# Reordering the last query-head pair against the first score chunks, with a new SBUF layout for the softmax-phase buffers

A Trainium2 kernel in raw Bass, reviewed for correctness before it was run.

## The reference

~~~python
import numpy as np
import jax
import jax.numpy as jnp
def _softmax(x, axis=-1):
    return jax.nn.softmax(x, axis=axis)
def _gelu(x):
    return jax.nn.gelu(x, approximate=True)
def _silu(x):
    return jax.nn.silu(x)
def _sigmoid(x):
    return jax.nn.sigmoid(x)
def _layernorm(x, axis=-1, eps=1e-05):
    m = jnp.mean(x, axis=axis, keepdims=True)
    v = jnp.var(x, axis=axis, keepdims=True)
    return (x - m) / jnp.sqrt(v + eps)
def _scatter_add(tgt, idx, src, axis=0):
    return tgt.at[idx].add(src)
def _segment_sum(src, seg, n):
    return jax.ops.segment_sum(src, seg, n)
kernel_name = 'mk_perceiver_d1_seqx_r4_8da7d9'
def setup_inputs(seed: int=0):
    np.random.seed(seed)
    _w = jnp.asarray
    def _rec_inputs():
        import jax
        import jax.numpy as jnp
        _rk = jax.random.key(seed)
        x = -0.0002928 + 1 * jax.random.normal(jax.random.fold_in(_rk, 1), (2, 256, 512), jnp.float32)
        _lenS = 256 - jax.random.randint(jax.random.fold_in(_rk, 7), (2,), 0, max(1, 256 // 4) + 1, jnp.int32)
        _lenS2 = 4096 - jax.random.randint(jax.random.fold_in(_rk, 8), (2,), 0, max(1, 4096 // 4) + 1, jnp.int32)
        _ctx_512P = jax.random.normal(jax.random.fold_in(_rk, 11), (2, 16, 128), jnp.float32)
        _ctx_512c = jax.random.dirichlet(jax.random.fold_in(_rk, 511), 0.3 * jnp.ones((16,), jnp.float32), (2, 4096))
        _ctx_512t = jnp.einsum('bsk,bkd->bsd', _ctx_512c, _ctx_512P)
        _ctx_512t = _ctx_512t * jax.lax.rsqrt(jnp.mean(jnp.square(_ctx_512t)) + 1e-12) * 0.953939
        ctx_512 = 0.000227908 + 0.99994 * (_ctx_512t + 0.3 * jax.random.normal(jax.random.fold_in(_rk, 611), (2, 4096, 128), jnp.float32))
        return (x, ctx_512)
    x, ctx_512 = _rec_inputs()
    def _L0_xattn_setup():
        import jax, jax.numpy as jnp
        import numpy as np
        B, S, L = (2, 256, 256)
        DIM_Q, H, K, D_C, D_CQ, R = (512, 16, 128, 128, 384, 64)
        def _rope_tables(length, dim):
            inv = 1.0 / 10000.0 ** (jnp.arange(0, dim, 2, dtype=jnp.float32) / dim)
            f = jnp.arange(length, dtype=jnp.float32)[:, None] * inv[None, :]
            sin = jnp.repeat(jnp.sin(f), 2, axis=-1)
            cos = jnp.repeat(jnp.cos(f), 2, axis=-1)
            return (sin, cos)
        def _rotate_half(x):
            half = x.shape[-1] // 2
            return jnp.concatenate([-x[..., half:], x[..., :half]], axis=-1)
        def _apply_rope(x, sin, cos):
            return x * cos + _rotate_half(x) * sin
        key = jax.random.key(seed)
        ks = jax.random.split(key, 8)
        return {'hidden_q': jax.random.normal(ks[0], (B, S, DIM_Q), jnp.float32), 'kv_c': jax.random.normal(ks[1], (B, L, D_C), jnp.float32), 'Wq': jax.random.normal(ks[2], (H * K, DIM_Q), jnp.float32) / np.sqrt(DIM_Q).astype(np.float32), 'w_kc_q': jax.random.normal(ks[3], (H, K, D_CQ), jnp.float32) / np.sqrt(K).astype(np.float32), 'w_kc_kv': jax.random.normal(ks[4], (H, K, D_C), jnp.float32) / np.sqrt(K).astype(np.float32), 'W_qr': jax.random.normal(ks[5], (H, D_CQ, R), jnp.float32) / np.float32(np.sqrt(D_CQ) * np.sqrt(R)), 'W_kr': jax.random.normal(ks[6], (H, D_C, R), jnp.float32) / np.sqrt(D_C).astype(np.float32), 'Wo': jax.random.normal(ks[7], (DIM_Q, H * K), jnp.float32) / np.sqrt(H * K).astype(np.float32)}
    _L0_xattn_all = _L0_xattn_setup()
    _L0_xattn_in = {k: v for k, v in _L0_xattn_all.items() if k in ('Wq', 'w_kc_q', 'w_kc_kv', 'W_qr', 'W_kr', 'Wo')}
    del _L0_xattn_all
    def _L0_attn_setup():
        import jax, jax.numpy as jnp
        import numpy as np
        B, N, D = (4, 1024, 512)
        H = 16
        KH = 16
        DK = D // H
        key = jax.random.key(seed)
        kx, kq, kk, kv, ko = jax.random.split(key, 5)
        s = 1.0 / np.sqrt(D).astype(np.float32)
        return {'x': jax.random.normal(kx, (B, N, D), jnp.float32), 'Wq': jax.random.normal(kq, (D, D), jnp.float32) * s, 'Wk': jax.random.normal(kk, (D, D), jnp.float32) * s, 'Wv': jax.random.normal(kv, (D, D), jnp.float32) * s, 'Wo': jax.random.normal(ko, (D, D), jnp.float32) * s}
    _L0_attn_all = _L0_attn_setup()
    _L0_attn_in = {k: v for k, v in _L0_attn_all.items() if k in ('Wq', 'Wk', 'Wv', 'Wo')}
    del _L0_attn_all
    def _L0_ffn_setup():
        import jax, jax.numpy as jnp
        import numpy as np
        DIM = 512
        HID = 1408
        ZERO_POINT = 128.0
        def _qlinear(x, wq, scale):
            W = (wq.astype(jnp.float32) - ZERO_POINT) * scale[:, None]
            return jnp.einsum('bsd,hd->bsh', x, W)
        key = jax.random.key(seed)
        ks = jax.random.split(key, 7)
        B, S = (4, 512)
        sg = jax.random.uniform(ks[1], (HID,)) * (0.02 / np.sqrt(DIM)) + 0.0001
        su = jax.random.uniform(ks[3], (HID,)) * (0.02 / np.sqrt(DIM)) + 0.0001
        sd = jax.random.uniform(ks[5], (DIM,)) * (0.02 / np.sqrt(HID)) + 0.0001
        return {'x': jax.random.normal(ks[0], (B, S, DIM), dtype=jnp.float32), 'wq_gate': jax.random.randint(ks[2], (HID, DIM), 0, 64, dtype=jnp.int32), 's_gate': sg, 'wq_up': jax.random.randint(ks[4], (HID, DIM), 0, 64, dtype=jnp.int32), 's_up': su, 'wq_down': jax.random.randint(ks[6], (DIM, HID), 0, 64, dtype=jnp.int32), 's_down': sd}
    _L0_ffn_all = _L0_ffn_setup()
    _L0_ffn_in = {k: v for k, v in _L0_ffn_all.items() if k in ('wq_gate', 's_gate', 'wq_up', 's_up', 'wq_down', 's_down')}
    del _L0_ffn_all
    return {'x': x, 'ctx_512': ctx_512, 'L0_xattn_Wq': _L0_xattn_in['Wq'], 'L0_xattn_w_kc_q': _L0_xattn_in['w_kc_q'], 'L0_xattn_w_kc_kv': _L0_xattn_in['w_kc_kv'], 'L0_xattn_W_qr': _L0_xattn_in['W_qr'], 'L0_xattn_W_kr': _L0_xattn_in['W_kr'], 'L0_xattn_Wo': _L0_xattn_in['Wo'], 'L0_attn_Wq': _L0_attn_in['Wq'], 'L0_attn_Wk': _L0_attn_in['Wk'], 'L0_attn_Wv': _L0_attn_in['Wv'], 'L0_attn_Wo': _L0_attn_in['Wo'], 'L0_ffn_wq_gate': _L0_ffn_in['wq_gate'], 'L0_ffn_s_gate': _L0_ffn_in['s_gate'], 'L0_ffn_wq_up': _L0_ffn_in['wq_up'], 'L0_ffn_s_up': _L0_ffn_in['s_up'], 'L0_ffn_wq_down': _L0_ffn_in['wq_down'], 'L0_ffn_s_down': _L0_ffn_in['s_down']}
def reference(x, ctx_512, L0_xattn_Wq, L0_xattn_w_kc_q, L0_xattn_w_kc_kv, L0_xattn_W_qr, L0_xattn_W_kr, L0_xattn_Wo, L0_attn_Wq, L0_attn_Wk, L0_attn_Wv, L0_attn_Wo, L0_ffn_wq_gate, L0_ffn_s_gate, L0_ffn_wq_up, L0_ffn_s_up, L0_ffn_wq_down, L0_ffn_s_down):
    import jax
    import jax.numpy as jnp
    def _L0_xattn_ref(hidden_q, kv_c, Wq, w_kc_q, w_kc_kv, W_qr, W_kr, Wo):
        import jax, jax.numpy as jnp
        import numpy as np
        B, S, L = (2, 256, 256)
        DIM_Q, H, K, D_C, D_CQ, R = (512, 16, 128, 128, 384, 64)
        def _rope_tables(length, dim):
            inv = 1.0 / 10000.0 ** (jnp.arange(0, dim, 2, dtype=jnp.float32) / dim)
            f = jnp.arange(length, dtype=jnp.float32)[:, None] * inv[None, :]
            sin = jnp.repeat(jnp.sin(f), 2, axis=-1)
            cos = jnp.repeat(jnp.cos(f), 2, axis=-1)
            return (sin, cos)
        def _rotate_half(x):
            half = x.shape[-1] // 2
            return jnp.concatenate([-x[..., half:], x[..., :half]], axis=-1)
        def _apply_rope(x, sin, cos):
            return x * cos + _rotate_half(x) * sin
        Bv, Sv, _ = hidden_q.shape
        _, Lv, _ = kv_c.shape
        q_hk = (hidden_q @ Wq.T).reshape(Bv, Sv, H, K)
        q_big = jnp.einsum('bshk,hkq->bshq', q_hk, w_kc_q)
        sin_q, cos_q = _rope_tables(Sv, D_CQ)
        q_big = _apply_rope(q_big, sin_q[None, :, None, :], cos_q[None, :, None, :])
        sin_k, cos_k = _rope_tables(Lv, D_C)
        kv_r = _apply_rope(kv_c, sin_k[None], cos_k[None])
        q_r = jnp.einsum('bshq,hqr->bhsr', q_big, W_qr)
        k_r = jnp.einsum('bld,hdr->bhlr', kv_r, W_kr)
        scores = jnp.einsum('bhsr,bhlr->bhsl', q_r, k_r)
        attn = jax.nn.softmax(scores, axis=-1)
        ctx_c = jnp.einsum('bhsl,bld->bhsd', attn, kv_r)
        ctx_lat = jnp.einsum('bhsd,hkd->bhsk', ctx_c, w_kc_kv)
        ctx = ctx_lat.transpose(0, 2, 1, 3).reshape(Bv, Sv, H * K)
        return ctx @ Wo.T
    def _L0_attn_ref(x, Wq, Wk, Wv, Wo):
        import jax, jax.numpy as jnp
        import numpy as np
        B, N, D = (4, 1024, 512)
        H = 16
        KH = 16
        DK = D // H
        b, n, d = x.shape
        q = (x @ Wq).reshape(b, n, H, DK)
        k = (x @ Wk).reshape(b, n, KH, DK)
        v = (x @ Wv).reshape(b, n, KH, DK)
        scores = jnp.einsum('bnhd,bnkd->bnhk', q, k)
        o = jnp.einsum('bnhk,bnkd->bnhd', scores, v)
        return o.reshape(b, n, d) @ Wo
    def _L0_ffn_ref(x, wq_gate, s_gate, wq_up, s_up, wq_down, s_down):
        import jax, jax.numpy as jnp
        import numpy as np
        DIM = 512
        HID = 1408
        ZERO_POINT = 128.0
        def _qlinear(x, wq, scale):
            W = (wq.astype(jnp.float32) - ZERO_POINT) * scale[:, None]
            return jnp.einsum('bsd,hd->bsh', x, W)
        gate = _qlinear(x, wq_gate, s_gate)
        gate = jax.nn.silu(gate)
        up = _qlinear(x, wq_up, s_up)
        return _qlinear(gate * up, wq_down, s_down)
    x = x + _L0_xattn_ref(_layernorm(x, axis=-1), ctx_512, L0_xattn_Wq, L0_xattn_w_kc_q, L0_xattn_w_kc_kv, L0_xattn_W_qr, L0_xattn_W_kr, L0_xattn_Wo)
    x = x + _L0_attn_ref(_layernorm(x, axis=-1), L0_attn_Wq, L0_attn_Wk, L0_attn_Wv, L0_attn_Wo)
    x = x + _L0_ffn_ref(_layernorm(x, axis=-1), L0_ffn_wq_gate, L0_ffn_s_gate, L0_ffn_wq_up, L0_ffn_s_up, L0_ffn_wq_down, L0_ffn_s_down)
    return x
_drawn_inputs = setup_inputs
def setup_inputs(seed=0):
    import zlib
    import numpy as np
    out = dict(_drawn_inputs(seed))
    spreads = {}
    factors = {'L0_ffn_s_gate': 8.0, 'L0_ffn_s_up': 8.0, 'L0_ffn_s_down': 8.0}
    for name, (base, spread) in spreads.items():
        noise = np.random.default_rng([zlib.crc32(name.encode()), seed]).standard_normal(out[name].shape)
        drawn = base * np.exp(spread * noise) if base else spread * noise
        out[name] = jnp.asarray(drawn.astype(out[name].dtype))
    for name, factor in factors.items():
        out[name] = (out[name] * factor).astype(out[name].dtype)
    return out
~~~

## The kernel before

This version passed the check below.

Parts that the change does not touch are left out, as marked.

~~~python
from contextlib import ExitStack
import numpy as np
import concourse.bass as bass
from concourse import mybir
F32 = mybir.dt.float32
F32R = mybir.dt.float32r
F16 = mybir.dt.float16
BF16 = mybir.dt.bfloat16
I32 = mybir.dt.int32
ALU = mybir.AluOpType
ACT = mybir.ActivationFunctionType
AX_X = mybir.AxisListType.X
P = 128
B, S, D = 2, 256, 512
NT = B * S // P
DC = D // P
H = 16
L = 4096
DCQ, R = 384, 64
QC = DCQ // P
CHUNK = 1024
NCH = L // CHUNK
HALF = 512
LB = L // P
TPH = S // P
NSTEP = NCH * TPH
PIECE = 512
NP = L // PIECE
HID = 1408
HC = HID // P
DK = D // H
NG = P // 8
EPS = 1e-5
ZERO_POINT = 128.0
PSCALE = 2.0 ** 14
EXP_BITS = 0x7F800000
EXP_ONE = 1 << 23
AHEAD = 9
FIRST = 5
KEPT = 6
DRAIN = 8
SPLIT_FROM, SPLIT_EVERY = 7, 8
EARLY_SIZES = 4
SPLITS = NP + H
RING = 3
TURNED = 4
SOON = 12
WO_COL = 1 + 2 * H
ROPE_TURNS = (1, 0, 2)
ROPE_STEPS = 9
NQT = B * H * TPH
def build(nc, x, ctx_kv, wq_t, w_kcq, w_qr, w_kr, w_kckv, wo_t, cos_q, sin_q, cos_k, sin_k,
          w_mix, w_gu, w_dn, s_gu, s_dn, out):
    with ExitStack() as stack:
        def sem(name):
            return stack.enter_context(nc.semaphore(name))
        def sb(st, name, shape, dt=F32):
            return st.enter_context(nc.sbuf_tensor(name, shape, dt))
        ps_s = stack.enter_context(nc.psum_tensor("ps_s", [P, 4, HALF], F32))
        ps_t = stack.enter_context(nc.psum_tensor("ps_t", [P, 2, HALF], F32))
        ps_o = stack.enter_context(nc.psum_tensor("ps_o", [P, 2, HALF], F32))
        ident = sb(stack, "ident", [P, P])
        rstd = sb(stack, "rstd", [P, NT])
        mhalf = sb(stack, "mhalf", [P, NT])
        minus = sb(stack, "minus", [P, 1])
        un_out = sb(stack, "un_out", [P, 1])
        with ExitStack() as st:
            wgu_raw = sb(st, "wgu_raw", [P, HC * 2 * DC * P], I32)
        with ExitStack() as st:
            wgu = sb(st, "wgu", [P, HC * 2 * DC * P], F32R)
        with ExitStack() as st:
            ctx16 = sb(st, "ctx16", [P, NQT, 2, P], F16)
            wo16 = sb(st, "wo16", [P, H, 2, D], F16)
        arena = sb(stack, "arena", [P, 2 * H * B * S])
        qctx = arena[:, 0:H * B * S]
        wo_abs = arena[:, H * B * S:2 * H * B * S]
        with ExitStack() as st:
            hT = sb(st, "hT", [P, 2, HC * S], F32R)
        with ExitStack() as st:
            wmix_lo = sb(st, "wmix_lo", [P, 3 * DC * D], F32R)
        with ExitStack() as st:
            kn = sb(st, "kn", [P, B, NP, 2, PIECE], F16)
        kvr = sb(stack, "kvr", [P, B, L])
        stats = sb(stack, "stats", [P, NT, 6])
        mv = sb(stack, "mv", [P, NT, 2])
        mask = sb(stack, "mask", [P, P])
        nmr = sb(stack, "nmr", [P, NT])
        with ExitStack() as keys:
            kt0 = sb(keys, "kt0", [P, NP, 2, PIECE], F16)
            kn_raw = sb(keys, "kn_raw", [P, PIECE])
            period = kn_raw[:, 0:P]
            ones = sb(keys, "ones", [P, P])
            kmax = sb(keys, "kmax", [P, NP + 1])
            qsum = sb(keys, "qsum", [P, 2 * H])
            bound = sb(keys, "bound", [P, WO_COL + 1])
            power = sb(keys, "power", [P, 4, WO_COL + 1], I32)
            kscale = power[:, 2, 0:1].bitcast(F32)
            kunscale = power[:, 3, 0:1].bitcast(F32)
            wscale = power[:, 2, WO_COL:WO_COL + 1].bitcast(F32)
            wunscale = power[:, 3, WO_COL:WO_COL + 1].bitcast(F32)
            unscale = sb(keys, "unscale", [P, H])
            against = sb(keys, "against", [P, H])
            with ExitStack() as once:
                x_in1 = sb(once, "x_in1", [P, NT, D])
            with ExitStack() as st:
                xnT_hi = sb(st, "xnT_hi", [P, DC, B * S], F32R)
                xnT_lo = sb(st, "xnT_lo", [P, DC, B * S], F32R)
            kt1 = sb(keys, "kt1", [P, NP, 2, PIECE], F16)
            with ExitStack() as st:
                cs_k = sb(st, "cs_k", [P, 2, 2, PIECE])
                krot = sb(st, "krot", [P, B, PIECE])
                with ExitStack() as once:
                    wq_s = sb(once, "wq_s", [P, 2, DC, P])
                wq_lo = sb(st, "wq_lo", [P, 2, DC, P], F32R)
                wq_hi = sb(st, "wq_hi", [P, 2, DC, P], F32R)
                wkcq_s = sb(st, "wkcq_s", [P, 2, DCQ])
                wkckv_s = sb(st, "wkckv_s", [P, 2, P])
                wot_s = sb(st, "wot_s", [P, 2, D])
                cosq = sb(st, "cosq", [P, QC, S])
                sinq = sb(st, "sinq", [P, QC, S])
                qhk = sb(st, "qhk", [P, 2, B * S])
                qrot = sb(st, "qrot", [P, 2, QC, B * S])
                wqr_s = sb(st, "wqr_s", [P, 2, 2, QC, R])
                wkr_s = sb(st, "wkr_s", [P, 2, P])
                qr_s = sb(st, "qr_s", [P, B * S])
                q_size = sb(st, "q_size", [P, B * S], BF16)
                qcos = sb(st, "qcos", [P, 3, QC, B * S])
                xn = qcos[:, :, :, :].rearrange("p i c s -> p (i c s)")[:, 0:NT * D]\
                    .rearrange("p (t d) -> p t d", d=D)
            with ExitStack() as st:
                nmax = sb(st, "nmax", [P, 2, NCH])
                nrow = sb(st, "nrow", [P, 2, 1])
                rsum = sb(st, "rsum", [P, 2, NCH])
                pair_sum = sb(st, "pair_sum", [P, 2])
                lsum = sb(st, "lsum", [P, 2, 1])
                lrec = sb(st, "lrec", [P, 2, 1])
                q_raw = sb(st, "q_raw", [P, P])
                q_hi = sb(st, "q_hi", [P, 3, P], F16)
                q_lo = sb(st, "q_lo", [P, 3, P], F16)
                whole = sb(st, "whole", [P, 40])
                sized = sb(st, "sized", [P, KEPT, CHUNK])
                p_both = sb(st, "p_both", [P, RING, 2, CHUNK], F16)
                pt_both = sb(st, "pt_both", [P, TURNED, 2, CHUNK // P, P], F16)
                c_both = sb(st, "c_both", [P, 2, TPH, 2, P], F16)
                beyond = sb(st, "beyond", [P, 384])
                prob = sb(st, "prob", [P, 2, CHUNK])
        xres = sb(stack, "xres", [P, NT, D])
        late = sb(stack, "late", [P, H, P])
        with ExitStack() as st:
            wdn_raw = sb(st, "wdn_raw", [P, HC, D], I32)
        with ExitStack() as st:
            wdn = sb(st, "wdn", [P, HC, D], F32R)
            yn = sb(st, "yn", [P, 2, D])
            nT_hi = sb(st, "nT_hi", [P, DC, TPH, P], F32R)
            nT_lo = sb(st, "nT_lo", [P, DC, TPH, P], F32R)
            wmix_hi = sb(st, "wmix_hi", [P, 3 * DC * D], F32R)
            qT = sb(st, "qT", [P, NG, P])
            kT = sb(st, "kT", [P, NG, P])
            vT = sb(st, "vT", [P, NG, P])
            vtok = sb(st, "vtok", [P, TPH, NG, DK])
            same = sb(st, "same", [P, TPH, 4, P])
            gact = late[:, 0:4, :].rearrange("p (i a) s -> p i (a s)", i=2)
            hid = late[:, 4:8, :].rearrange("p (i a) s -> p i (a s)", i=2)
            dsc = late[:, 8:12, :].rearrange("p a s -> p (a s)")
            sdn = late[:, 12:16, :].rearrange("p a s -> p (a s)")
            sgu = sb(st, "sgu", [P, HC, 2])
            mixT = sb(st, "mixT", [P, 2 * DC, P])
        kt = (kt0, kt1)
        wmix = kvr[:, :, :].rearrange("p b c -> p (b c)")
        hT_hi, hT_lo = hT[:, 0, :], hT[:, 1, :]
        x_in = [sem(f"x_in{i}") for i in range(2)]
        x_again = [sem(f"x_again{t}") for t in range(NT)]
        tab_in = sem("tab_in")
        cs_in = [sem(f"cs_in{i}") for i in range(2)]
        wq_in = [sem(f"wq_in{i}") for i in range(2)]
        wkcq_in = [sem(f"wkcq_in{i}") for i in range(2)]
        wrest_in = [sem(f"wrest_in{i}") for i in range(2)]
        wqr_in = [sem(f"wqr_in{i}") for i in range(2)]
        const_ok = sem("const_ok")
        st_ln = sem("st_ln")
        var_ok = sem("var_ok")
        rstd_ok = sem("rstd_ok")
        nmr_ok = sem("nmr_ok")
        xn_ok = sem("xn_ok")
        xnT_mm = sem("xnT_mm")
        xnTh_ok = sem("xnTh_ok")
        xnT_ok = sem("xnT_ok")
        wqh_ok = sem("wqh_ok")
        wq_ok = sem("wq_ok")
        a_done = sem("a_done")
        b_done = sem("b_done")
        r_done = sem("r_done")
        d_done = sem("d_done")
        c_done = sem("c_done")
        qhk_ok = sem("qhk_ok")
        qr_ok = sem("qr_ok")
        d_ok = sem("d_ok")
        qabs_ok = sem("qabs_ok")
        rope = sem("rope")
        kmax_ok = sem("kmax_ok")
        qsum_ok = sem("qsum_ok")
        wsum_ok = sem("wsum_ok")
        bound_mm = sem("bound_mm")
        bound_ok = sem("bound_ok")
        power_ok = sem("power_ok")
        krope = sem("krope")
        kt_in = [sem(f"kt_in{c}") for c in range(NCH)]
        kt_next = sem("kt_next")
        knh_done = sem("knh_done")
        kn_done = sem("kn_done")
        s_done = sem("s_done")
        m_done = sem("m_done")
        exp_done = sem("exp_done")
        pt_in = [sem(f"pt_in{i}") for i in range(TURNED)]
        hi_done = sem("hi_done")
        lo_done = sem("lo_done")
        pv_done = sem("pv_done")
        nrow_done = sem("nrow_done")
        pair_ok = sem("pair_ok")
        lsum_ok = sem("lsum_ok")
        lrec_ok = sem("lrec_ok")
        ctx_half = sem("ctx_half")
        ctx_done = sem("ctx_done")
        ctx_in = [sem(f"ctx_in{i}") for i in range(2)]
        split_raw = sem("split_raw")
        split_half = sem("split_half")
        wo_done = sem("wo_done")
        qh_done = sem("qh_done")
        q_scaled = sem("q_scaled")
        q_ready = sem("q_ready")
# ... lines 231 to 293 left out
        KN_DONE = B * NP
        NCHUNK = NQT * NCH
        T0 = 4 * H
        @block.sync
        def _(sp):
# ... lines 299 to 361 left out
            def turn_contexts(p):
                sp.wait_ge(ctx_done, 2 * (p + 1))
                sp.dma_start(ctx16[:, 2 * p:2 * p + 2].rearrange("d t a q -> d (t a) q"),
                             c_both[:, p % 2].rearrange("q t a d -> q (t a d)"), transpose=True)\
                  .then_inc(ctx_in[p % 2], 16)
            def load_mix(m):
# ... lines 368 to 480 left out
                split_query(t)
            for t in range(NQT):
                if t == 3 * NCH:
                    pool.wait_ge(power_ok, 4 + 6 + 8)
                    pool.wait_ge(qabs_ok, H)
                if t + 3 < NQT:
                    split_query(t + 3)
                row_sum(t)
            norm_root(("x", 0))
            for norm in NORMS[1:]:
                norm_root(norm)
        @block.scalar
        def _(act):
            act.dma_start(x_in1[:, 2:4, :], x_v[:, 2:4, :]).then_inc(x_in[1], 16)
            act.wait_ge(mask_mm, 1)
            nc.scalar.copy(mask[:, :], ps_o[:, 0, 0:P]).then_inc(mask_ok, 1)
            def round_wq(i, k):
                act.wait_ge(wq_in[i], 16 * k)
                nc.scalar.copy(wq_hi[:, i, :, :], wq_s[:, i, :, :]).then_inc(wqh_ok, 1)
            def take_qhk(h, i):
                act.wait_ge(a_done, h + 1)
                nc.scalar.copy(qhk[:, i, :], ps_t[:, 0, :]).then_inc(qhk_ok, 1)
            def take_d(h):
                act.wait_ge(d_done, h + 1)
                nc.scalar.copy(wo_abs[:, h * D:(h + 1) * D], ps_o[:, 1, :]).then_inc(d_ok, 1)
            def take_qr(p):
                act.wait_ge(r_done, p + 1)
                nc.scalar.copy(qr_s[:, :], ps_o[:, 0, :] if p == H // 2 - 1 else ps_t[:, 1, :]).then_inc(qr_ok, 1)
            def take_qabs(p):
                act.wait_ge(c_done, 2 * p + 2)
                for h in (2 * p, 2 * p + 1):
                    last = p == H // 2 - 1
                    src = ps_o[:, 1 if last else 0, :] if h % 2 == 0 else ps_o[:, 0, :] if last else ps_s[:, 3, :]
                    dst = qctx.rearrange("p (b c) -> p b c", b=B)[:, :, h * S:(h + 1) * S]
                    nc.scalar.copy(dst, src.rearrange("p (b s) -> p b s", b=B)).then_inc(qabs_ok, 1)
            def size_queries(p):
                act.wait_ge(qabs_ok, 2 * p + 2)
                if p == H // 2 - 2:
                    act.wait_ge(wsum_ok, 2 * EARLY_SIZES)
                for h in (2 * p, 2 * p + 1):
                    if h:
                        act.wait_ge(qsum_ok, h)
                    src = qctx.rearrange("p (b c) -> p b c", b=B)[:, :, h * S:(h + 1) * S]
                    nc.scalar.activation(q_size[:, :].rearrange("p (b s) -> p b s", b=B), src, ACT.Abs,
                                         accum_out=qsum[:, h:h + 1]).then_inc(qsum_ok, 1)
            def size_weights(p):
                act.wait_ge(d_ok, 2 * p + 2)
                act.wait_ge(qsum_ok, H - 4 if p < EARLY_SIZES else H)
                for h in (2 * p, 2 * p + 1):
                    if h:
                        act.wait_ge(wsum_ok, h)
                    nc.scalar.activation(q_size[:, :], wo_abs[:, h * D:(h + 1) * D], ACT.Abs,
                                         accum_out=qsum[:, H + h:H + h + 1]).then_inc(wsum_ok, 1)
            def take_bound(k, c0, c1):
                act.wait_ge(bound_mm, k + 1)
                src = ps_o[:, 0 if k < 2 else 1, 0:c1 - c0]
                nc.scalar.copy(bound[:, c0:c1], src).then_inc(bound_ok, 1)
            round_wq(0, 1)
            for c in range(DC):
                act.wait_ge(xnT_mm, c + 1)
                nc.scalar.copy(xnT_hi[:, c, :], ps_s[:, c, :]).then_inc(xnTh_ok, 1)
            take_d(0)
            round_wq(1, 1)
            take_qhk(0, 0)
            take_qhk(1, 1)
            round_wq(0, 2)
            take_qhk(2, 0)
            take_d(1)
            for p in range(H // 2 - 1):
                round_wq(1, p + 2)
                take_qhk(2 * p + 3, 1)
                if p:
                    size_queries(p - 1)
                take_d(2 * p + 2)
                take_qr(p)
                if p == 4:
                    take_bound(0, 0, 1)
                if p == 6:
                    take_bound(1, 1, 1 + SOON)
                if 2 * p + 4 < H:
                    round_wq(0, p + 3)
                    take_qhk(2 * p + 4, 0)
                take_d(2 * p + 3)
                take_qabs(p)
            take_qr(H // 2 - 1)
            for p in range(EARLY_SIZES):
                size_weights(p)
            take_qabs(H // 2 - 1)
            def take_hi(n):
                if n >= RING:
                    act.wait_ge(pt_in[(n - RING) % TURNED], 16 * ((n - RING) // TURNED + 1))
                act.wait_ge(exp_done, n + 1)
                nc.scalar.mul(p_hi(n), prob[:, n % 2, :], PSCALE).then_inc(hi_done, 1)
            def exponents(n):
                i, c, t = n // NCH % 2, n % NCH, n // NCH
                act.wait_ge(nrow_done, t + 1)
                if c == 0 and t >= 2:
                    act.wait_ge(pair_ok, t - 1)
                if n >= 2:
                    act.wait_ge(lo_done, n - 1)
                nc.scalar.activation(prob[:, n % 2, :], sized[:, n % KEPT, :], ACT.Exp, bias=nrow[:, i, :],
                                     scale=-1.0, accum_out=rsum[:, i, c:c + 1]).then_inc(exp_done, 1)
            def scale_up(k):
                if k:
                    act.wait_ge(kn_done, NP + min(k, NP))
                    if k > NP:
                        act.wait_ge(wo_done, k - NP)
                else:
                    act.wait_ge(kn_done, NP)
                if k == NP:
                    act.wait_ge(power_ok, 4 + 6 + 8)
                src, _, _, scale = split_place(k)
                nc.scalar.mul(kn_raw[:, :], src, scale).then_inc(split_raw, 1)
            def high_half(k):
                act.wait_ge(split_raw, k + 1)
                nc.scalar.copy(split_place(k)[1], kn_raw[:, :]).then_inc(split_half, 1)
            def take_context(t):
                act.wait_ge(pv_done, NCH * (t + 1))
                act.wait_ge(lrec_ok, t + 1)
                p = t // TPH
                if p >= 2:
                    act.wait_ge(ctx_in[p % 2], 16 * (p // 2))
                nc.scalar.mul(c_both[:, p % 2, t % TPH, 0, :], ps_o[:, t % 2, 0:P],
                              lrec[:, t % 2, :]).then_inc(ctx_half, 1)
            for n in range(NCHUNK):
                exponents(n)
                take_hi(n)
                if n in (2, 4):
                    size_queries(H // 2 - 3 + n // 2)
                if 6 <= n < 6 + 2 * (H // 2 - EARLY_SIZES) and n % 2 == 0:
                    size_weights(EARLY_SIZES + (n - 6) // 2)
                if n == 3 * NCH + 2:
                    take_bound(2, 1 + SOON, WO_COL)
                k = (n - SPLIT_FROM) // SPLIT_EVERY
                if 0 <= k < SPLITS and (n - SPLIT_FROM) % SPLIT_EVERY == 0:
                    scale_up(k)
                if 0 <= k < SPLITS and (n - SPLIT_FROM) % SPLIT_EVERY == 1:
                    high_half(k)
                if n % NCH == 0 and n >= 2 * NCH:
                    take_context(n // NCH - 2)
            take_context(NQT - 2)
            take_context(NQT - 1)
            def normalise(norm):
                k, t = NORMS.index(norm), norm[1]
                act.wait_ge(nmr_ok, k + 1)
                before = [FULL[m] for m in NORMS[:k] if m[1] % 2 == t % 2]
                if before:
                    act.wait_ge(full, max(before))
                nc.scalar.activation(yn[:, t % 2, :], xres[:, t, :], ACT.Identity, bias=nmr[:, t:t + 1],
                                     scale=rstd[:, t:t + 1]).then_inc(yn_ok, 1)
            def take(item, dst):
                act.wait_ge(full, FULL[item])
                nc.scalar.copy(dst, bank(item)).then_inc(act_free, 1)
            def heads(name, p, n, dst):
                act.wait_ge(full, FULL[name, p, n])
                for u in range(TPH):
                    for a in range(4):
                        last = nc.scalar.copy(by_head(dst, n, a, u), of_head((name, p, n), a, u))
                last.then_inc(act_free, 1)
            def half_values(p, n):
                act.wait_ge(full, FULL["v", p, n])
                for u in range(TPH):
                    for a in range(2):
                        last = nc.scalar.copy(by_head(vT, n, a, u), of_head(("v", p, n), a, u))
                last.then_inc(vh_ok, 1)
            def split_mix(m):
                act.wait_ge(wmix_in[m], 16)
                cols = slice(m * DC * D, (m + 1) * DC * D)
                nc.scalar.copy(wmix_hi[:, cols], wmix[:, cols]).then_inc(wmixh_ok, 1)
            def values(t):
                take(("vt", t), vtok[:, t % 2, :, :].rearrange("p g d -> p (g d)"))
            def mixed(t, j):
                act.wait_ge(full, FULL["o", t, j])
                for a in range(4):
                    last = nc.scalar.copy(mixed_to(t, j, a), mixed_of(t, j, a))
                last.then_inc(act_free, 1)
            def norm_columns(norm):
                t = norm[1]
                act.wait_ge(full, FULL[norm])
                nc.scalar.copy(nT_hi[:, :, t % 2, :],
                               bank(norm).rearrange("p (c s) -> p c s", c=DC)).then_inc(nh_ok, 1)
            def shift_gu(j):
                n = 2 * DC * P
                act.wait_ge(wgu_in[j], 16)
                cols = slice(j * n, (j + 1) * n)
                nc.scalar.activation(wgu[:, cols], wgu_raw[:, cols], ACT.Copy, bias=-ZERO_POINT, scale=1.0).then_inc(wgu_ok, 1)
            def shift_down(k):
                act.wait_ge(wdn_in, 16 * 3)
                w = wdn[:, :, :].rearrange("p c n -> p (c n)")
                raw = wdn_raw[:, :, :].rearrange("p c n -> p (c n)")
                n = HC * D // 4
                cols = slice(k * n, (k + 1) * n)
                nc.scalar.activation(w[:, cols], raw[:, cols], ACT.Copy, bias=-ZERO_POINT, scale=1.0).then_inc(wdn_ok, 1)
            def silu_gate(p, j):
                n = HC * p + j
                act.wait_ge(full, FULL["gu", p, j])
                if n >= 2:
                    act.wait_ge(dve_free, FREE["gu", (n - 2) // HC, (n - 2) % HC])
                nc.scalar.activation(gact[:, n % 2, :], bank(("gu", p, j))[:, 0:S], ACT.Silu,
                                     scale=sgu[:, j, 0:1]).then_inc(gact_ok, 1)
            def round_hidden(p, j):
                n = HC * p + j
                act.wait_ge(dve_free, FREE["gu", p, j])
                if p:
                    act.wait_ge(full, FULL["down", TPH - 1])
                nc.scalar.copy(hT_hi[:, j * S:(j + 1) * S], hid[:, n % 2, :]).then_inc(hh_ok, 1)
            normalise(("x", 0))
            split_mix(0)
            normalise(("x", 1))
            split_mix(1)
            norm_columns(("x", 0))
            norm_columns(("x", 1))
# ... lines 693 to 740 left out
        def _(dve):
# ... lines 742 to 845 left out
            def take_lo(n):
                dve.wait_ge(hi_done, n + 1)
                nc.vector.scalar_tensor_tensor(out=p_lo(n), in0=prob[:, n % 2, :], scalar=PSCALE,
                                               in1=p_hi(n), op0=ALU.mult, op1=ALU.subtract).then_inc(lo_done, 1)
            def chunk_maximum(n):
# ... lines 851 to 869 left out
            def context_low(t):
                dve.wait_ge(ctx_half, t + 1)
                c = c_both[:, t // TPH % 2, t % TPH]
                nc.vector.scalar_tensor_tensor(out=c[:, 1, :], in0=ps_o[:, t % 2, 0:P], scalar=lrec[:, t % 2, :],
                                               in1=c[:, 0, :], op0=ALU.mult, op1=ALU.subtract).then_inc(ctx_done, 1)
# ... lines 875 to 1028 left out
        def _(pe):
# ... lines 1030 to 1084 left out
                    o = ps_o[:, 1 if last_pair else 0, :] if i == 0 else ps_o[:, 0, :] if last_pair else ps_s[:, 3, :]
                    rows = slice(i * R, (i + 1) * R)
                    nc.tensor.matmul(o, wkr_s[rows, p % 2, :], qr_s[rows, :], start=True, stop=True).then_inc(c_done, 1)
            def add_up(o, parts):
                nc.tensor.matmul(o, ones[:, :], parts, start=True, stop=True).then_inc(bound_mm, 1)
            value_weights(0)
            for c in range(DC):
                for t in range(NT):
                    if c == 0:
                        pe.wait_ge(xn_ok, t + 1)
                    last = nc.tensor.transpose(ps_s[:, c, t * P:(t + 1) * P], xn[:, t, c * P:(c + 1) * P], ident[:, :])
                last.then_inc(xnT_mm, 1)
            q_head(0, 0, True)
            q_wide(0, 0, 1, True)
            q_head(1, 1)
            q_wide(1, 1, 1)
            q_head(2, 0)
            value_weights(1)
            for p in range(H // 2 - 1):
                q_wide(2 * p + 2, 0, p + 2)
                q_head(2 * p + 3, 1)
                value_weights(2 * p + 2)
                q_rotated(p)
                if p == 4:
                    pe.wait_ge(qabs_ok, 2 * p)
                    pe.wait_ge(kmax_ok, NP + 1)
                    add_up(ps_o[:, 0, 0:1], kmax[:, NP:NP + 1])
                if p == 6:
                    pe.wait_ge(qsum_ok, SOON)
                    add_up(ps_o[:, 0, 0:SOON], qsum[:, 0:SOON])
                q_wide(2 * p + 3, 1, p + 2)
                if 2 * p + 4 < H:
                    q_head(2 * p + 4, 0)
                value_weights(2 * p + 3)
                q_absorbed(p)
            def free_slot(k):
                if k >= RING:
                    pe.wait_ge(m_done, k - RING + 1)
                elif k == 0:
                    pe.wait_ge(qhk_ok, H)
                    pe.wait_ge(qr_ok, H // 2 - 1)
                else:
                    pe.wait_ge(rope, ROPE_STEPS * H)
                    pe.wait_ge(qabs_ok, H - 2)
            def scores(n):
                b, t, c = n // (NCHUNK // B), n // NCH, n % NCH
                free_slot(n)
                if c == 0:
                    pe.wait_ge(q_ready, t + 1)
                if t == 0:
                    pe.wait_ge(kt_in[c], 16 * 2)
                elif n == NCHUNK // B:
                    pe.wait_ge(kt_next, 16 * NP)
                for a in range(2):
                    o = slot(n)[:, a, :]
                    hi, lo = kt[b][:, 2 * c + a, 0, :], kt[b][:, 2 * c + a, 1, :]
                    nc.tensor.matmul(o, q_hi[:, t % 3, :], hi, start=True, stop=False)
                    nc.tensor.matmul(o, q_hi[:, t % 3, :], lo, start=False, stop=False)
                    last = nc.tensor.matmul(o, q_lo[:, t % 3, :], hi, start=False, stop=True)
                last.then_inc(s_done, 1)
            def weighed_keys(n):
                b, t, c = n // (NCHUNK // B), n // NCH, n % NCH
                if c == 0 and t >= 2:
                    pe.wait_ge(ctx_done, t - 1)
                if n < NCH:
                    pe.wait_ge(kn_done, 2 * (n + 1))
                elif n == NCHUNK // B:
                    pe.wait_ge(kn_done, KN_DONE)
                o = ps_o[:, t % 2, 0:P]
                pe.wait_ge(pt_in[n % TURNED], 16 * (n // TURNED + 1))
                pt_hi, pt_lo = pt_both[:, n % TURNED, 0], pt_both[:, n % TURNED, 1]
                per = PIECE // P
                for k in range(CHUNK // P):
                    p, keys = 2 * c + k // per, slice(k % per * P, (k % per + 1) * P)
                    nc.tensor.matmul(o, pt_hi[:, k, :], kn[:, b, p, 0, keys], start=(n % NCH + k == 0), stop=False)
                    nc.tensor.matmul(o, pt_hi[:, k, :], kn[:, b, p, 1, keys], start=False, stop=False)
                for k in range(CHUNK // P):
                    p, keys = 2 * c + k // per, slice(k % per * P, (k % per + 1) * P)
                    last = nc.tensor.matmul(o, pt_lo[:, k, :], kn[:, b, p, 0, keys], start=False,
                                            stop=(c == NCH - 1 and k == CHUNK // P - 1))
                last.then_inc(pv_done, 1)
            scores(0)
            scores(1)
            scores(2)
            q_rotated(H // 2 - 1)
            scores(3)
            q_absorbed(H // 2 - 1)
            for n in range(4, AHEAD):
                scores(n)
            pe.wait_ge(qabs_ok, H)
            def empty(item):
                k = TAIL.index(item)
                if k >= BANKS:
                    before = TAIL[k - BANKS]
                    if before[0] == "c":
                        pe.wait_ge(out_free, before[1] + 1)
                    elif before[0] in ACT_TAKES or before[:2] in ACT_TAKES:
                        pe.wait_ge(act_free, FREE[before])
                    else:
                        pe.wait_ge(dve_free, FREE[before])
                elif k == 6:
                    pe.wait_ge(ctx_done, NQT)
                else:
                    pe.wait_ge(m_done, NCHUNK)
                return bank(item)
            def context_head(t, h):
                if h == 0:
                    for i in range(2):
                        pe.wait_ge(ctx_in[i], 16 * (NQT // 8) * (t // TPH + 1))
                    if t < 3:
                        empty(("c", t))
                    else:
                        pe.wait_ge(ctx_done, NQT)
                    pe.wait_ge(wo_done, H)
                n = ctx_tile(t, h) // P
                o = out_bank(t)
                nc.tensor.matmul(o, ctx16[:, n, 0, :], wo16[:, h, 0, :], start=(h == 0), stop=False)
                nc.tensor.matmul(o, ctx16[:, n, 0, :], wo16[:, h, 1, :], start=False, stop=False)
                last = nc.tensor.matmul(o, ctx16[:, n, 1, :], wo16[:, h, 0, :], start=False, stop=(h == H - 1))
                if h == H - 1:
                    last.then_inc(full if t < 3 else out_full, 1)
            for n in range(NCHUNK):
                if n == 3 * NCH:
                    pe.wait_ge(ctx_done, 2)
                    pe.wait_ge(qsum_ok, H)
                    pe.wait_ge(wsum_ok, H)
                    add_up(ps_o[:, 1, 0:WO_COL - 1 - SOON], qsum[:, SOON:2 * H])
                if n + AHEAD < NCHUNK:
                    scores(n + AHEAD)
                if n == 3 * NCH:
                    pe.wait_ge(bound_ok, 3)
                weighed_keys(n)
                if n >= NCHUNK - DRAIN:
                    for h in range(H):
                        if h * DRAIN // H == n - (NCHUNK - DRAIN):
                            context_head(0, h)
            def turn(item, src):
                o = empty(item)
                for k in range(4):
                    last = nc.tensor.transpose(o[:, k * P:(k + 1) * P], src(k), ident[:, :])
                last.then_inc(full, 1)
            def turn_norm(kind, t):
                pe.wait_ge(yn_ok, NORMS.index((kind, t)) + 1)
                turn((kind, t), lambda c: yn[:, t % 2, c * P:(c + 1) * P])
            def mix_in(p, names):
                pe.wait_ge(dve_free, FREE["x", 2 * p + 1])
                for name in names:
                    m = "qkv".index(name)
                    pe.wait_ge(wmixl_ok, m + 1)
                    for n in range(2):
                        o = empty((name, p, n))
                        for i in range(2):
                            for c in range(DC):
                                w = (m * DC + c) * D + (2 * n + i) * P
                                cols = o[:, i * S:(i + 1) * S]
                                hi = nT_hi[:, c, :, :].rearrange("p u s -> p (u s)")
                                lo = nT_lo[:, c, :, :].rearrange("p u s -> p (u s)")
                                nc.tensor.matmul(cols, wmix_hi[:, w:w + P], hi, start=(c == 0), stop=False)
                                nc.tensor.matmul(cols, wmix_hi[:, w:w + P], lo, start=False, stop=False)
                                last = nc.tensor.matmul(cols, wmix_lo[:, w:w + P], hi, start=False,
                                                        stop=(c == DC - 1))
                        last.then_inc(full, 1)
            def mix_values(p):
                pe.wait_ge(dve_free, FREE["v", p, 1])
                o = [empty(("vt", 2 * p + u)) for u in range(TPH)]
                for g in range(NG):
                    for u in range(TPH):
                        rows = slice(u * DK, (u + 1) * DK)
                        last = nc.tensor.transpose(o[u][:, g * DK:(g + 1) * DK], vT[rows, g, :], ident[rows, rows])
                        if g == NG - 1:
                            last.then_inc(full, 1)
            def mix_scores(p, j):
# ... lines 1257 to 1365 left out
MIX_EARLY = _pair("s", 0, 0) + _pair("vt", 0)
# ... lines 1367 to 1369 left out
LATE = _pair("s", 1, 0) + _gate_up(0, 0, 1) + _pair("vt", 1) + _pair("s", 1, 1) + _gate_up(0, 1, 2)
# ... lines 1371 to 1373 left out
TAIL = ([("c", 0), ("c", 1), ("c", 2), ("x", 0), ("x", 1)] + _mix_in(0, "qkv")
        + MIX_EARLY + [("x", 2), ("mo", 0), ("x", 3), ("mo", 1)] + _mix_in(1, "qkv") + [("f", 0), ("f", 1)] + LATE
        + [("f", 2), ("f", 3), ("down", 0), ("down", 1)] + _gate_up(1, 0, HC) + [("down", 2), ("down", 3)])
BANKS = 7
EARLY_GU = 4
ACT_TAKES = ("q", "vt", ("o", 0), ("o", 2))
FULL = {item: k + 1 for k, item in enumerate(TAIL)}
FREE = {}
# ... lines 1382 to 1384 left out
NORMS = [("x", 0), ("x", 1), ("x", 2), ("x", 3), ("f", 0), ("f", 1), ("f", 2), ("f", 3)]
NORM_TURNS = NORMS
# ... lines 1387 to 1396 left out
def kernel(x, ctx_512, L0_xattn_Wq, L0_xattn_w_kc_q, L0_xattn_w_kc_kv, L0_xattn_W_qr, L0_xattn_W_kr,
# ... lines 1398 to 1436 left out
    for name, a in ins.items():
        a = np.ascontiguousarray(a)
        arrays[f"{name}_dram"] = a
        aps[name] = nc.dram_tensor(f"{name}_dram", list(a.shape), mybir.dt.from_np(a.dtype), kind="ExternalInput").ap()
    out = nc.dram_tensor("out_dram", [B, S, D], F32, kind="ExternalOutput").ap()
# ... lines 1442 to 1445 left out
~~~

## The change

The change starts the softmax pipeline sooner. The tensor engine computes score chunks 3, 4 and 5 around the last pair's rotation and absorption, and the scalar engine takes that pair's results inside the chunk loop, after chunks 0 and 1, where it used to take them before the loop. Since some query-preparation buffers now stay live into the first chunks, the softmax buffers that share their memory are laid out again: `prob` moves to the front, `pt_both` to the end, and the spacer `beyond` goes away.

~~~diff
--- before.py
+++ after.py
@@ -137,14 +137,13 @@
                 q_raw = sb(st, "q_raw", [P, P])
                 q_hi = sb(st, "q_hi", [P, 3, P], F16)
                 q_lo = sb(st, "q_lo", [P, 3, P], F16)
                 whole = sb(st, "whole", [P, 40])
+                prob = sb(st, "prob", [P, 2, CHUNK])
                 sized = sb(st, "sized", [P, KEPT, CHUNK])
                 p_both = sb(st, "p_both", [P, RING, 2, CHUNK], F16)
+                c_both = sb(st, "c_both", [P, 2, TPH, 2, P], F16)
                 pt_both = sb(st, "pt_both", [P, TURNED, 2, CHUNK // P, P], F16)
-                c_both = sb(st, "c_both", [P, 2, TPH, 2, P], F16)
-                beyond = sb(st, "beyond", [P, 384])
-                prob = sb(st, "prob", [P, 2, CHUNK])
         xres = sb(stack, "xres", [P, NT, D])
         late = sb(stack, "late", [P, H, P])
         with ExitStack() as st:
             wdn_raw = sb(st, "wdn_raw", [P, HC, D], I32)
@@ -561,12 +560,10 @@
                     round_wq(0, p + 3)
                     take_qhk(2 * p + 4, 0)
                 take_d(2 * p + 3)
                 take_qabs(p)
-            take_qr(H // 2 - 1)
             for p in range(EARLY_SIZES):
                 size_weights(p)
-            take_qabs(H // 2 - 1)
             def take_hi(n):
                 if n >= RING:
                     act.wait_ge(pt_in[(n - RING) % TURNED], 16 * ((n - RING) // TURNED + 1))
                 act.wait_ge(exp_done, n + 1)
@@ -604,8 +601,12 @@
                               lrec[:, t % 2, :]).then_inc(ctx_half, 1)
             for n in range(NCHUNK):
                 exponents(n)
                 take_hi(n)
+                if n == 0:
+                    take_qr(H // 2 - 1)
+                if n == 1:
+                    take_qabs(H // 2 - 1)
                 if n in (2, 4):
                     size_queries(H // 2 - 3 + n // 2)
                 if 6 <= n < 6 + 2 * (H // 2 - EARLY_SIZES) and n % 2 == 0:
                     size_weights(EARLY_SIZES + (n - 6) // 2)
@@ -1165,12 +1166,14 @@
                 last.then_inc(pv_done, 1)
             scores(0)
             scores(1)
             scores(2)
+            scores(3)
             q_rotated(H // 2 - 1)
-            scores(3)
+            scores(4)
+            scores(5)
             q_absorbed(H // 2 - 1)
-            for n in range(4, AHEAD):
+            for n in range(6, AHEAD):
                 scores(n)
             pe.wait_ge(qabs_ok, H)
             def empty(item):
                 k = TAIL.index(item)
~~~

## The check

The check is the build for the chip, then a run in the instruction-level simulator with its race detector on. The run must end, and the outputs must be finite and agree with the reference within bounds. The ways it can end:

A. it passes
B. a data race: two accesses to the same memory (SBUF, PSUM or DRAM) that nothing orders, a PSUM bank conflict among them
C. a semaphore race: a wait that different increments can meet, or an increment or clear that is not ordered with a wait and can change what the wait sees
D. deadlock or hang: instructions wait on each other for ever, whether the build finds the cycle, the simulator stops, or the run times out
E. NaN or inf turns up in an output or on the way
F. wrong values: finite, but they differ from the reference by more than the check allows
G. a read of memory that was never written or still holds another tile's data, or an access out of bounds
H. the build refuses the kernel: no space, an operand or instruction that the hardware rules do not allow, or a check of the builder such as low-precision accumulation
I. the chip stops the program with an error

## The review, before the run

The two `ExitStack` scopes after `kt1` start at the same address, so offsets decide what is safe. The figures are bytes per partition from that base. Alignment padding of the small tensors may move the second scope by about 100 bytes.

**First scope, unchanged.** `cs_k` is at 0, `krot` at 8192, `wq_lo`/`wq_hi` at 12288, `cosq` at 28672, `sinq` at 31744 and `qhk` at 34816. `qrot` is 38912–51200, `wqr_s` 51200–54272, `wkr_s` 54272–55296, `qr_s` 55296–57344 and `q_size` 57344–58368. `qcos` follows.

**Second scope, before.** `pt_both` was 39168–55552, `c_both` 55552–57600, `beyond` 57600–59136, and `prob` started at 59136. Nothing used early in the loop touched `q_size`.

**Second scope, after.** `prob` is 2304–10496, `sized` 10496–35072, `p_both` 35072–47360, `c_both` 47360–49408 and `pt_both` 49408–65792. Slots of `pt_both` are 4096 bytes, so slot 1 is 53504–57600 and slot 2 is 57600–61696.

**Least trusted place: `q_size` under `pt_both`.** `q_size` is still written inside the loop. `size_queries` runs at n = 2 and 4, and `size_weights` at n = 6, 8, 10 and 12. Each call writes the whole 1024 bytes through `nc.scalar.activation(q_size...)`.
- The first 256 bytes are the last low-half block of slot 1. The other 768 are the first three high-half blocks of slot 2.
- Slots 1 and 2 are filled by the transposing DMAs of chunks 1, 2, 5, 6, 9, 10 and so on. `weighed_keys` reads them after `pt_in[n % TURNED]`.
- The waits in `size_queries` and `size_weights` are on `qabs_ok`, `qsum_ok`, `wsum_ok` and `d_ok`. None concerns a transpose or `pv_done`.
- At n = 2 the scalar engine has seen only `lo_done` 1. Chunk 1's transpose may be in flight.
- At n = 4, `take_hi(4)` has waited for `pt_in[1]`, so chunk 1 has landed. Nothing says that the tensor engine has read it.
- `qsum_ok` is next awaited on the tensor engine at n = 12, too late to order these accesses.

These are unordered write/write and write/read pairs. A late write would also put bf16 magnitudes into fp16 probabilities. A padding shift of 100 bytes does not remove the overlap.

**`qrot` against `p_both`.** `p_hi(0)` ends at 37120, clear of `qrot`. `p_lo(0)` reaches 39168 and overlaps `qrot` by 256 bytes. It is safe if the vector engine passes `chunk_maximum(4)` first, since scores(4) follows `q_rotated(7)`; `FIRST = 5` suggests that, but the loop is not shown. `take_hi(1)` follows `take_qr(7)`, which waits `r_done`.

**`wkr_s` and `qr_s` against slot 1.** These are safe if chunk 6's maximum precedes `take_lo(1)`, because scores(6) follows `q_absorbed(7)`.

**`sized` and `prob` over old tables.** scores(1) waits for `rope` at `ROPE_STEPS * H`, which covers `cosq` and `sinq`. The tensor engine's reads of `qhk` and the weights precede scores(0). Key rotation should be finished by the `kmax_ok` wait.

**Deadlock.** exponents(0) needs `nrow_done` 1, hence scores(3), which now precedes `q_rotated(7)`. `take_qr(7)` then frees `q_absorbed(7)`. scores(4) and scores(5) need `m_done` 2 and 3. exponents(1) and `take_hi(1)` need no weighed chunk. No cycle found.

**PSUM.** The last pair uses `ps_o`. `weighed_keys(0)` still follows `pe.wait_ge(qabs_ok, H)`. Score slots are guarded by `m_done`.

**Counts.** `take_qr` and `take_qabs` each still run once for the last pair. `size_queries(7)` at n = 4 finds `qabs_ok` at 16, raised at n = 1.

**Space and tail.** The scope shrinks and stays below the first scope's 76800. Arithmetic and dtypes do not change. The tail's `yn` now lies over another softmax buffer and `wmix_hi` over other parts of `sized` and `p_both`, but their first writes follow the context chain. The early load of `wdn_raw` reaches about the end of `whole`; its waits are not shown.

Chances: A 5%, B 88%, C 1%, D 2%, E 1%, F 2%, G 1%, H 0%, I 0%.

Forecast: B

## The result

The version failed with a data race.

~~~text
RaceCondition: Single-core race (core 0)
WRITE(pt_both) without proper synchronization with prior op WRITE(q_size) which is Activation instruction #107, but this WRITE is only synchronized with Activation instructions through #102. The current op is SDMA packets on HWDGE queue of SP (qSPDynamicHW) engines 0,1,2,3,4,5,6,7,8,9,10,11,12,13,14,15 (#116 on engine 0).
Prior Instruction I-2378 : ACT Activation wait:S[qsum_ok]>=12 out=[dt.bfloat16@q_size_set:[[512, 128], [1, 512]], dt.float32@qsum_set+12:[[32, 128], [1, 1]]] in=[dt.float32@arena_set+3072:[[16384, 128], [4096, 2], [1, 256]], 0, 1, 0] func=ActivationFunctionType.Abs  update:S[qsum_ok]++1
Current Instruction I-232 :  SP DmaTransposeAnt wait:S[lo_done]>=2 out=[dt.float16@pt_both_set+2048:[[8192, 128], [128, 16], [1, 128]]] in=[dt.float16@p_both_set+2048:[[6144, 128], [1, 2048]]] tile_src_rows=16 tile_src_cols=128  update:S[pt_in1]+=16
~~~

## The repair

A later version passed the same check. Against the failing version:

~~~diff
--- before.py
+++ after.py
@@ -137,18 +137,19 @@
                 q_raw = sb(st, "q_raw", [P, P])
                 q_hi = sb(st, "q_hi", [P, 3, P], F16)
                 q_lo = sb(st, "q_lo", [P, 3, P], F16)
                 whole = sb(st, "whole", [P, 40])
                 prob = sb(st, "prob", [P, 2, CHUNK])
                 sized = sb(st, "sized", [P, KEPT, CHUNK])
                 p_both = sb(st, "p_both", [P, RING, 2, CHUNK], F16)
                 c_both = sb(st, "c_both", [P, 2, TPH, 2, P], F16)
                 pt_both = sb(st, "pt_both", [P, TURNED, 2, CHUNK // P, P], F16)
+                a_size = sb(st, "a_size", [P, B * S], BF16)
         xres = sb(stack, "xres", [P, NT, D])
         late = sb(stack, "late", [P, H, P])
         with ExitStack() as st:
             wdn_raw = sb(st, "wdn_raw", [P, HC, D], I32)
         with ExitStack() as st:
             wdn = sb(st, "wdn", [P, HC, D], F32R)
             yn = sb(st, "yn", [P, 2, D])
             nT_hi = sb(st, "nT_hi", [P, DC, TPH, P], F32R)
             nT_lo = sb(st, "nT_lo", [P, DC, TPH, P], F32R)
@@ -514,27 +515,29 @@
                     nc.scalar.copy(dst, src.rearrange("p (b s) -> p b s", b=B)).then_inc(qabs_ok, 1)
             def size_queries(p):
                 act.wait_ge(qabs_ok, 2 * p + 2)
                 if p == H // 2 - 2:
                     act.wait_ge(wsum_ok, 2 * EARLY_SIZES)
                 for h in (2 * p, 2 * p + 1):
                     if h:
                         act.wait_ge(qsum_ok, h)
                     src = qctx.rearrange("p (b c) -> p b c", b=B)[:, :, h * S:(h + 1) * S]
-                    nc.scalar.activation(q_size[:, :].rearrange("p (b s) -> p b s", b=B), src, ACT.Abs,
+                    junk = q_size if p < H // 2 - 2 else a_size
+                    nc.scalar.activation(junk[:, :].rearrange("p (b s) -> p b s", b=B), src, ACT.Abs,
                                          accum_out=qsum[:, h:h + 1]).then_inc(qsum_ok, 1)
             def size_weights(p):
                 act.wait_ge(d_ok, 2 * p + 2)
                 act.wait_ge(qsum_ok, H - 4 if p < EARLY_SIZES else H)
                 for h in (2 * p, 2 * p + 1):
                     if h:
                         act.wait_ge(wsum_ok, h)
-                    nc.scalar.activation(q_size[:, :], wo_abs[:, h * D:(h + 1) * D], ACT.Abs,
+                    junk = q_size if p < EARLY_SIZES else a_size
+                    nc.scalar.activation(junk[:, :], wo_abs[:, h * D:(h + 1) * D], ACT.Abs,
                                          accum_out=qsum[:, H + h:H + h + 1]).then_inc(wsum_ok, 1)
             def take_bound(k, c0, c1):
                 act.wait_ge(bound_mm, k + 1)
                 src = ps_o[:, 0 if k < 2 else 1, 0:c1 - c0]
                 nc.scalar.copy(bound[:, c0:c1], src).then_inc(bound_ok, 1)
             round_wq(0, 1)
             for c in range(DC):
                 act.wait_ge(xnT_mm, c + 1)
                 nc.scalar.copy(xnT_hi[:, c, :], ps_s[:, c, :]).then_inc(xnTh_ok, 1)
~~~

## Which parts matter

Each of these was run through the same check:

- only the part of the repair at lines 146 to 146 (from `xres = sb(stack, "xres", [P, NT, D])`) of the failing version: failed with a data race, as before
- the repair without its part at lines 523 to 523 (from `nc.scalar.activation(q_size[:, :].rearrange("p (b s) -> p b s", b=B), `) of the failing version: failed with a data race, as before
- the repair without its part at lines 531 to 531 (from `nc.scalar.activation(q_size[:, :], wo_abs[:, h * D:(h + 1) * D], ACT.A`) of the failing version: failed with a data race ("RaceCondition: Single-core race (core 0) / WRITE(q_size) without proper synchronization with prior op READ(pt_both) which is PE instruction #452, but this WRITE is only synchronized with PE instructions through #399. / Prior Instruction I-7813 :  PE Matmult out=[dt.float32@ps_o_set:[[1024, 128], [1, 128]]] in=[dt.float16@kn_set+3328:[[16384, 128], [1, 128]], dt.float16@pt_both_set+3840:[[8192, 128], [1, 128]]] start_tensor_calc=False stop_tensor_calc=False tile_size=(128, 128) tile_position=(0, 0) ")

## Why

**Fault.** The scratch output `q_size` is still written inside the chunk loop, and the new layout puts `pt_both` on its bytes. The two scopes share a base, so in bytes per partition, without padding:
- `q_size` is at 57344–58368.
- Before the change, those bytes lay under the end of `c_both` and under the spacer `beyond`. No other line shown uses `beyond`. The `c_both` part is not filled until `take_context(3)` and what follows it, at trip n = 20, after the last `q_size` write at n = 12.
- After the change, `pt_both` runs 49408–65792. Slot 1 is 53504–57600 and slot 2 is 57600–61696, so `q_size` covers the end of slot 1 and the start of slot 2.

**The message.**
- The prior instruction waits for `qsum_ok` 12, accumulates to `qsum_set+12` and reads `arena_set+3072`, which is 12 × 256. It is head 12, the first activation of `size_queries(6)`, called at n = 2.
- The current instruction waits for `lo_done` 2, reads `p_both` slot 1, writes `pt_both_set+2048` (slot 1) and increments `pt_in1`. It is chunk 1's transpose.
- `lo_done` 2 comes from `take_lo(1)`, which waits for `take_hi(1)`. That orders the transpose after `take_hi(1)` on the scalar engine and nothing later.
- After `take_hi(1)` the scalar engine issues the two copies of `take_qabs(7)`, `exponents(2)`, `take_hi(2)`, then head 12's activation. It is the fifth after, which fits #102 and #107.
- In the other direction, `size_queries` waits only on `qabs_ok`, `wsum_ok` and `qsum_ok`. None concerns a transpose.

**Repair.** A new buffer `a_size` goes after `pt_both`, away from every softmax buffer. `size_queries(6)`, `size_queries(7)` and `size_weights(4)` to `size_weights(7)`, the calls made inside the loop, write there. Earlier calls keep `q_size`. They precede `take_hi(0)` on the scalar engine, and chunk 1's transpose follows through `hi_done` and `lo_done`; the waits of the other transposes are not shown.

This cures the fault and does not merely silence the check. The elementwise result is junk, only `accum_out` is wanted, and it no longer lands in live data. No wait was added.

The runs show that the new buffer alone is not enough and that neither of the two other parts can be left out:
- The `a_size` line alone fails as before, since nothing uses it.
- Without the `size_queries` part, the race is as before.
- Without the `size_weights` part, a second race appears: a `q_size` write against a matmul's read of `pt_both_set+3840`. That is slot 1, low half, k = 6. `kn_set+3328` is piece 3, high half, keys from 256, which also gives c = 1, k = 6, batch 0. If #399 is the last matmul of `scores(9)`, then 24 for `weighed_keys(0)`, 6 for `scores(10)` and 16 + 7 in `weighed_keys(1)` make #452, so chunk 1 fits.

That read shows that the overlap in slot 1 exceeds 256 bytes, since it reaches block 6. This fits small padding in front of `prob`.

**Not at fault.** The new order of `scores`, `q_rotated` and `q_absorbed`, and the moved `take_qr` and `take_qabs`, stand unchanged in the version that passed.

**Not settled.** The exact padding is not shown. No printed message names slot 2, though the arithmetic puts most of `q_size` there. Putting the spacer back, or adding a wait on `pv_done`, was not run.

## On a chip

Yes, it could do harm: an activation write that lands after the transpose and before the matmul replaces fp16 probabilities with bf16 magnitudes. This rests on the code and on the Trainium skill, "Trainium Architecture — The Big Picture", which says that engines run in parallel, are ordered only by semaphores, and that unsynchronised access to one memory is a real hazard. No chip run is shown, and in the simulated order reported first the activation wrote before the transpose, which for that pair would do no harm.

## The review in hindsight

The review named the fault, the buffers and the letter. The deciding step was to lay out both scopes in bytes and then ask which tensors of the older scope are still written inside the loop: "`q_size` is still written inside the loop. `size_queries` runs at n = 2 and 4". It then listed the waits of `size_queries` and `size_weights` and found none on a transpose. "At n = 2 the scalar engine has seen only `lo_done` 1. Chunk 1's transpose may be in flight" is the pair that the tool reported. "Nothing says that the tensor engine has read it" foresaw the write/read kind of race that appeared when the `size_weights` part of the repair was left out.

One detail was slightly off. The review gave slot 1's overlap as "the last low-half block", which is k = 7, from unpadded offsets. The later run names k = 6, so the overlap is larger. The review had allowed for a padding shift of about 100 bytes and said that it would not remove the overlap, so its conclusion does not depend on this.

## What to carry to other kernels

When buffers of one scope are moved over those of another, list every tensor of the older scope that is still written or read after the newer scope comes into use, junk outputs beside an `accum_out` included. For each overlap, check that a semaphore orders the two users in the direction needed; a wait on the producer of the input does not by itself show who owns the output's bytes. Before removing a spacer, work out which live bytes lay under it, and when a scratch output is moved, move it in every late caller, since each of the two helpers here raced by itself.
